# A change to a kernel

A Trainium2 kernel in Tile for eight cores. Each change is traced through the code before it is run; then its result is given, and at the end why.

## The inputs

From the reference program:

~~~python
kernel_name = 'mk_seq_postln_d1_jaxref_r8_8c2ba1'
~~~

The reference program's inputs, by name, type and shape, before any split over the cores:

~~~text
L0_attn_tokens: bfloat16 [8, 512, 128]
L0_attn_norm_w: bfloat16 [128]
L0_attn_Wq: bfloat16 [128, 1024]
L0_attn_Wkv: bfloat16 [128, 2048]
L0_attn_Wo: bfloat16 [1024, 128]
L0_attn_q_gamma: bfloat16 [16, 64]
L0_attn_k_gamma: bfloat16 [16, 64]
L0_ffn_rms_w: bfloat16 [128]
L0_ffn_gate_w: bfloat16 [8, 128]
L0_ffn_W1: bfloat16 [8, 128, 512]
L0_ffn_b1: bfloat16 [8, 512]
L0_ffn_W2: bfloat16 [8, 512, 128]
L0_ffn_b2: bfloat16 [8, 128]
~~~

## The kernel

This version passes the check below. Lines that stand in the diff are not repeated here, as marked.

~~~python
import concourse.bass as bass
from concourse import mybir
from concourse.masks import make_identity
F32 = mybir.dt.float32
F16 = mybir.dt.float16
BF16 = mybir.dt.bfloat16
U32 = mybir.dt.uint32
# ... lines 8 to 17 stand in the diff
    nc = tc.nc
    x_d = ins["L0_attn_tokens"]
    out_d = outs[0]
# ... lines 21 to 47 stand in the diff
        nc.sync.dma_start(out=w1[:], in_=ins["L0_ffn_W1"][:, :, :].rearrange("e d f -> d e f"))
        w2 = cp.tile([128, 4, 8, 128], BF16, name="w2")
        for fc in range(4):
            nc.sync.dma_start(
                out=w2[:, fc], in_=ins["L0_ffn_W2"][:, fc * 128 : (fc + 1) * 128, :].rearrange("e p d -> p e d")
            )
        b1 = cp.tile([8, 512], BF16, name="b1")
# ... lines 55 to 176 stand in the diff
            else:
                sts = [ps_s.tile([128, 1024], F32, tag="s", name="st")]
                dst = [sts[0][:, 0:512], sts[0][:, 512:1024]]
            for jb in range(4):
                for h in range(2):
                    pr = slice(h * 64, (h + 1) * 64)
                    nc.tensor.matmul(
                        dst[h][:, jb * ni : (jb + 1) * ni],
                        kn[p][pr, jb * 128 : (jb + 1) * 128],
# ... lines 186 to 197 stand in the diff
                    for jb in range(4):
                        nc.tensor.matmul(
                            po[:, ib, h, :],
                            pe[:, h, jb * ni + ib * 128 : jb * ni + (ib + 1) * 128],
                            vaug[:, jb, 2 * p + h, :],
                            start=(jb == 0), stop=(jb == 3),
                        )
            rec = wp.tile([128, nib, 2], F32, tag="rec", name="rec")
            nc.vector.reciprocal(rec[:], po[:, :, :, 64])
            for ib in range(nib):
                nc.vector.tensor_tensor(
                    a_sb[ib0 + ib][:, p * 128 : (p + 1) * 128].rearrange("p (h d) -> p h d", h=2),
                    po[:, ib, :, 0:64],
# ... lines 211 to 323 stand in the diff
            src = y_out[:, ib0 : ib0 + nib].rearrange("p b d -> p (b d)")
            dst = gath[ci]
            with tc.collective(replica_groups=[list(range(8))], shared_outs=[dst[:]], sems=1) as cc:
# ... lines 327 to 350 stand in the diff
~~~

## The check

Each version is built for the chip and then run in the instruction-level simulator with its race detector on. The run must end, and the outputs must be finite and agree with the reference within bounds. A version can fail by a data race, a semaphore race, a deadlock, NaN or inf, wrong values, a read of memory that it has not written, or a refusal by the build. The simulator fills memory that was never written with NaN and refuses most reads of bytes that still belong to an earlier tile. Tile gives a tile its slot at its first write; tiles of one tag take their slots in the order in which the code first writes them, while other ready work may be reordered; a deadlock over slots is found when the kernel is built.

## Change 1, to the kernel above

~~~diff
--- before.py
+++ after.py
@@ -8,10 +8,11 @@
 ALU = mybir.AluOpType
 ACTF = mybir.ActivationFunctionType
 AX = mybir.AxisListType
+ET = mybir.EngineType
 H = 16
-DH = 64
 NP = 8
 SHIFT = -0.75
+NSQ = 3
 def input_shard_spec():
     return {"L0_attn_tokens": (("core_a", "core_b", "hbm"), None, None)}
 def kernel(tc, ins, outs):
@@ -21,27 +22,31 @@
     with (
         tc.sbuf_pool(name="const", bufs=1) as cp,
         tc.sbuf_pool(name="work", bufs=2) as wp,
+        tc.sbuf_pool(name="work4", bufs=5) as w4,
         tc.sbuf_pool(name="big", bufs=3) as bp,
         tc.psum_pool(name="ps_s", bufs=2) as ps_s,
         tc.psum_pool(name="ps_o", bufs=1) as ps_o,
         tc.psum_pool(name="ps_m", bufs=3) as ps_m,
     ):
+        def mtile(shape, dt=F32):
+            return ps_m.tile(shape, dt, tag="m", name="m")
         x_bf = cp.tile([128, 4, 128], BF16, name="x_bf")
-        nc.sync.dma_start(out=x_bf[:], in_=x_d[0].rearrange("(b p) d -> p b d", p=128))
-        wq = cp.tile([128, 1024], BF16, name="wq")
-        wkv = cp.tile([128, 2048], BF16, name="wkv")
-        nc.scalar.dma_start(out=wkv[:, 0:1024], in_=ins["L0_attn_Wkv"][:, 0:1024])
-        nc.sync.dma_start(out=wq[:], in_=ins["L0_attn_Wq"][:, :])
+        nc.sync.dma_start(out=x_bf[:], in_=x_d[0].rearrange("(p b) d -> p b d", b=4))
+        nwc = cp.tile([128, 1], BF16, name="nwc")
+        nc.scalar.dma_start(out=nwc[:], in_=ins["L0_attn_norm_w"][:, None])
+        wqk = cp.tile([128, 2, 1024], BF16, name="wqk")
+        nc.sync.dma_start(out=wqk[:, 1], in_=ins["L0_attn_Wkv"][:, 0:1024])
+        nc.scalar.dma_start(out=wqk[:, 0], in_=ins["L0_attn_Wq"][:, :])
         rows = cp.tile([32, 128], BF16, name="rows")
         nc.gpsimd.memset(rows[:], 0.0)
         qg = ins["L0_attn_q_gamma"][:, :].rearrange("(p t) d -> p (t d)", t=2)
         kg = ins["L0_attn_k_gamma"][:, :].rearrange("(p t) d -> p (t d)", t=2)
-        nc.scalar.dma_start(out=rows[0:8, :], in_=qg)
-        nc.scalar.dma_start(out=rows[8:16, :], in_=kg)
-        nc.scalar.dma_start(out=rows[16:17, :], in_=ins["L0_attn_norm_w"][None, :])
-        nc.scalar.dma_start(out=rows[17:18, :], in_=ins["L0_ffn_rms_w"][None, :])
-        nc.scalar.dma_start(out=rows[18:26, :], in_=ins["L0_ffn_gate_w"][:, :])
-        nc.sync.dma_start(out=wkv[:, 1024:2048], in_=ins["L0_attn_Wkv"][:, 1024:2048])
+        nc.sync.dma_start(out=rows[0:8, :], in_=qg)
+        nc.sync.dma_start(out=rows[8:16, :], in_=kg)
+        nc.sync.dma_start(out=rows[17:18, :], in_=ins["L0_ffn_rms_w"][None, :])
+        nc.sync.dma_start(out=rows[18:26, :], in_=ins["L0_ffn_gate_w"][:, :])
+        wv = cp.tile([128, 1024], BF16, name="wv")
+        nc.sync.dma_start(out=wv[:], in_=ins["L0_attn_Wkv"][:, 1024:2048])
         wo = cp.tile([128, NP, 128], BF16, name="wo")
         nc.sync.dma_start(out=wo[:], in_=ins["L0_attn_Wo"][:, :].rearrange("(p k) d -> k p d", k=128))
         w1 = cp.tile([128, 8, 512], BF16, name="w1")
@@ -55,122 +60,113 @@
         nc.sync.dma_start(out=b1[:], in_=ins["L0_ffn_b1"][:, :])
         b2 = cp.tile([8, 128], BF16, name="b2")
         nc.sync.dma_start(out=b2[:], in_=ins["L0_ffn_b2"][:, :])
+        junk = cp.tile([128, 512], BF16, name="junk")
+        nc.vector.memset(junk[:], 0.0)
         idf = cp.tile([128, 128], F32, name="idf")
         make_identity(nc, idf[:])
         idh = cp.tile([128, 128], F16, name="idh")
-        nc.vector.tensor_copy(idh[:], idf[:])
         idb = cp.tile([128, 128], BF16, name="idb")
-        nc.vector.tensor_copy(idb[:], idf[:])
         bones = cp.tile([128, 2], BF16, name="bones")
-        nc.vector.memset(bones[:], 0.0)
-        nc.vector.memset(bones[0:64, 0:1], 1.0)
-        nc.vector.memset(bones[64:128, 1:2], 1.0)
         nhalf = cp.tile([128, 16], F32, name="nhalf")
         nc.vector.memset(nhalf[:], -0.5)
         shift = cp.tile([128, 1], F32, name="shift")
         nc.vector.memset(shift[:], SHIFT)
         iota8 = cp.tile([128, 8], F32, name="iota8")
         nc.gpsimd.iota(iota8[:], pattern=[[1, 8]], base=0, channel_multiplier=0, allow_small_or_imprecise_dtypes=True)
-        selq = cp.tile([8, 128], BF16, name="selq")
-        selk = cp.tile([8, 128], BF16, name="selk")
-        psel = ps_m.tile([128, 512], F32, tag="m", name="psel")
-        hm = cp.tile([128, 16], F32, name="hm")
-        nc.vector.memset(hm[:], 0.0)
-        for off in (0, 4):
-            nc.vector.memset(hm[0:64, off : off + 1], 1.0)
-            nc.vector.memset(hm[64:128, off + 1 : off + 2], 1.0)
-            nc.vector.memset(hm[0:64, 8 + off + 2 : 8 + off + 3], 1.0)
-            nc.vector.memset(hm[64:128, 8 + off + 3 : 8 + off + 4], 1.0)
-        nc.tensor.transpose(psel[0:8, 0:128], hm[:, 0:8], idf[:])
-        nc.tensor.transpose(psel[0:8, 128:256], hm[:, 8:16], idf[:])
-        nc.vector.tensor_copy(selq[:], psel[0:8, 0:128])
-        nc.vector.tensor_copy(selk[:], psel[0:8, 128:256])
-        pcol = ps_m.tile([128, 32], BF16, tag="m", name="pcol")
-        nc.tensor.transpose(pcol[:], rows[:], idb[0:32, 0:32])
-        cols = cp.tile([128, 32], F32, name="cols")
-        nc.vector.tensor_copy(cols[:], pcol[:])
-        nw = cols[:, 16:17]
-        rw = cols[:, 17:18]
-        gk1 = cp.tile([128, 8], F32, name="gk1")
-        nc.vector.tensor_scalar(gk1[:], cols[:, 8:16], 1.0, 64.0 / 50.0, ALU.add, ALU.mult)
-        G = cp.tile([128, 8], F32, name="G")
-        nc.vector.scalar_tensor_tensor(G[:], cols[:, 0:8], 1.0, gk1[:], ALU.add, ALU.mult)
-        gw = cp.tile([128, 8], F32, name="gw")
-        nc.vector.tensor_scalar(gw[:], cols[:, 18:26], rw, None, ALU.mult)
-        xsq = wp.tile([128, 4, 128], F32, name="xsq")
-        nc.vector.tensor_tensor(xsq[:], x_bf[:], x_bf[:], ALU.mult)
-        ssx = wp.tile([128, 4], F32, name="ssx")
-        nc.vector.tensor_reduce(ssx[:], xsq[:], AX.X, ALU.add)
-        nc.vector.tensor_scalar(ssx[:], ssx[:], 1.0 / 128.0, 1.1920928955078125e-07, ALU.mult, ALU.add)
-        rx = wp.tile([128, 4], F32, name="rx")
-        nc.gpsimd.tensor_tensor(rx[:], ssx[:], nhalf[:, 0:4], ALU.pow)
-        xr = wp.tile([128, 4, 128], F16, name="xr")
-        pxt = ps_m.tile([128, 512], F16, tag="m", name="pxt")
-        for b in range(4):
-            nc.vector.tensor_scalar(xr[:, b], x_bf[:, b], rx[:, b : b + 1], None, ALU.mult)
-            nc.tensor.transpose(pxt[:, b * 128 : (b + 1) * 128], xr[:, b], idh[:])
-        xnT = cp.tile([128, 512], F16, name="xnT")
-        nc.vector.tensor_scalar(xnT[:], pxt[:], nw, None, ALU.mult)
+        nc.vector.memset(bones[:], 0.0)
+        nc.vector.memset(bones[0:64, 0:1], 1.0)
+        nc.vector.memset(bones[64:128, 1:2], 1.0)
         vaug = cp.tile([128, 4, H, 65], F16, name="vaug")
-        nc.gpsimd.memset(vaug[:, :, :, 64:65], 1.0)
         qn = [cp.tile([128, 512], F16, name=f"qn{p}") for p in range(NP)]
         kn = [cp.tile([128, 512], F16, name=f"kn{p}") for p in range(NP)]
-        def prep(p):
-            raws = []
-            pss = ps_m.tile([128, 2, 4, 2], F32, tag="m", name="pss")
-            for t, w in ((0, wq), (1, wkv)):
-                pp = ps_m.tile([128, 512], F32, tag="m", name="pp")
-                nc.tensor.matmul(pp[:], w[:, p * 128 : (p + 1) * 128], xnT[:], start=True, stop=True)
-                raw = wp.tile([128, 512], F16, tag=f"raw{t}", name="raw")
-                if p < 2 and t == 0:
-                    nc.scalar.copy(raw[:], pp[:])
+        a_sb = [cp.tile([128, 1024], F16, name=f"a{i}") for i in range(4)]
+        aT = [cp.tile([128, NP, 128], F16, name=f"aT{i}") for i in range(4)]
+        y_out = cp.tile([128, 4, 128], BF16, name="y_out")
+        wqkf = cp.tile([128, 2, 1024], F16, name="wqkf")
+        wvf = cp.tile([128, 1024], F16, name="wvf")
+        nwf = cp.tile([128, 1], F32, name="nwf")
+        xT = cp.tile([128, 512], BF16, name="xT")
+        ms = cp.tile([128, 4], F32, name="ms")
+        mse = cp.tile([128, 4], F32, name="mse")
+        g4 = cp.tile([128, 4], F32, name="g4")
+        rx = cp.tile([128, 4], F32, name="rx")
+        cols = cp.tile([128, 32], F32, name="cols")
+        gk1 = cp.tile([128, 8], F32, name="gk1")
+        G = cp.tile([128, 8], F32, name="G")
+        gw = cp.tile([128, 8], F32, name="gw")
+        rw = cols[:, 17:18]
+        xc = cp.tile([128, 4, 128], F32, name="xc")
+        nmx = cp.tile([128, 4], F32, name="nmx")
+        woc = cp.tile([128, NP, 128], F16, name="woc")
+        wom = cp.tile([128, NP], F32, name="wom")
+        raws = {}
+        sqs = {}
+        rss = {}
+        def A1(p, act_sq):
+            for t in (1, 0):
+                pp = mtile([128, 512])
+                nc.tensor.matmul(pp[:], wqkf[:, t, p * 128 : (p + 1) * 128], xT[:], start=True, stop=True)
+                raw = w4.tile([128, 512], F32, tag=f"raw{t}", name="raw")
+                sq = wp.tile([128, 512], BF16, tag=f"sq{t}", name="sq")
+                if act_sq:
+                    nc.scalar.activation(sq[:], pp[:], ACTF.Square)
+                nc.vector.tensor_copy(raw[:], pp[:])
+                if not act_sq:
+                    if t == 1:
+                        nc.gpsimd.tensor_tensor(sq[:], raw[:], raw[:], ALU.mult)
+                    else:
+                        nc.vector.tensor_tensor(sq[:], raw[:], raw[:], ALU.mult)
+                raws[p, t] = raw
+                sqs[p, t] = sq
+        def A2(p, use_sqrt):
+            pss = mtile([128, 2, 4, 2])
+            for t in (1, 0):
+                for b in range(4):
+                    nc.tensor.matmul(
+                        pss[:, t, b, :], sqs[p, t][:, b * 128 : (b + 1) * 128], bones[:], start=True, stop=True
+                    )
+            gs = wp.tile([128, 2, 4, 2], F32, tag="gs", name="gs")
+            gsq = g4[:].unsqueeze(2).to_broadcast([128, 4, 2])
+            nc.vector.tensor_tensor(gs[:], pss[:], gsq.unsqueeze(1).to_broadcast([128, 2, 4, 2]), ALU.max)
+            rs = w4.tile([128, 2, 4, 2], F32, tag="rs", name="rs")
+            if use_sqrt:
+                nc.scalar.activation(gs[:], gs[:], ACTF.Sqrt)
+                nc.vector.reciprocal(rs[:], gs[:])
+            else:
+                nc.gpsimd.tensor_tensor(
+                    rs[:].rearrange("p t b h -> p (t b h)"), gs[:].rearrange("p t b h -> p (t b h)"), nhalf[:], ALU.pow
+                )
+            rss[p] = rs
+        def B(p):
+            rs = rss[p]
+            for t in (1, 0):
+                pb = mtile([128, 512])
+                for b in range(4):
+                    nc.tensor.transpose(
+                        pb[:, b * 128 : (b + 1) * 128], rs[:, t, b, :].unsqueeze(2).to_broadcast([128, 2, 64]), idf[:]
+                    )
+                if t == 1:
+                    nc.vector.tensor_tensor(kn[p][:], raws[p, 1][:], pb[:], ALU.mult)
                 else:
-                    nc.vector.tensor_copy(raw[:], pp[:])
-                sq = wp.tile([128, 512], BF16, tag=f"sq{t}", name="sq")
-                if t == 0:
-                    nc.vector.tensor_tensor(sq[:], raw[:], raw[:], ALU.mult)
-                else:
-                    nc.gpsimd.tensor_tensor(sq[:], raw[:], raw[:], ALU.mult)
-                for b in range(4):
-                    nc.tensor.matmul(pss[:, t, b, :], sq[:, b * 128 : (b + 1) * 128], bones[:], start=True, stop=True)
-                raws.append(raw)
-            gs = wp.tile([128, 4, 2, 2], F32, tag="gs", name="gs")
-            nc.vector.tensor_scalar(gs[:], pss[:].rearrange("p t b h -> p b t h"), 1e-24, None, ALU.max)
-            rs = wp.tile([128, 4, 4], F32, tag="rs", name="rs")
-            nc.gpsimd.tensor_tensor(
-                rs[:].rearrange("p a b -> p (a b)"), gs[:].rearrange("p b t h -> p (b t h)"), nhalf[:], ALU.pow
+                    nc.vector.scalar_tensor_tensor(
+                        qn[p][:], raws[p, 0][:], G[:, p : p + 1], pb[:], ALU.mult, ALU.mult
+                    )
+        def V(b, c, eng):
+            pv = mtile([128, 512])
+            nc.tensor.matmul(
+                pv[:], xT[:, b * 128 : (b + 1) * 128], wvf[:, c * 512 : (c + 1) * 512], start=True, stop=True
             )
-            hl = wp.tile([128, 4, 2, 4], BF16, tag="hl", name="hl")
-            nc.vector.tensor_copy(hl[:, :, 0], rs[:])
-            nc.vector.tensor_tensor(hl[:, :, 1], rs[:], hl[:, :, 0], ALU.subtract)
-            prt = ps_m.tile([8, 512], BF16, tag="m", name="prt")
-            for b in range(4):
-                nc.tensor.transpose(prt[:, b * 128 : (b + 1) * 128], hl[:, b].rearrange("p a b -> p (a b)"), idb[:])
-            rT = wp.tile([8, 512], BF16, tag="rT", name="rT")
-            nc.vector.tensor_copy(rT[:], prt[:])
-            pbq = ps_m.tile([128, 512], F32, tag="m", name="pbq")
-            nc.tensor.matmul(pbq[:], selq[:], rT[:], start=True, stop=True)
-            nc.vector.scalar_tensor_tensor(qn[p][:], raws[0][:], G[:, p : p + 1], pbq[:], ALU.mult, ALU.mult)
-            pbk = ps_m.tile([128, 512], F32, tag="m", name="pbk")
-            nc.tensor.matmul(pbk[:], selk[:], rT[:], start=True, stop=True)
-            nc.vector.tensor_tensor(kn[p][:], raws[1][:], pbk[:], ALU.mult)
-        def vproj():
-            for b in range(4):
-                for c in range(2):
-                    pv = ps_m.tile([128, 512], F32, tag="m", name="pv")
-                    nc.tensor.matmul(
-                        pv[:], xnT[:, b * 128 : (b + 1) * 128], wkv[:, 1024 + c * 512 : 1024 + (c + 1) * 512],
-                        start=True, stop=True,
-                    )
-                    nc.scalar.copy(
-                        vaug[:, b, c * 8 : (c + 1) * 8, 0:64], pv[:].rearrange("p (h d) -> p h d", d=64)
-                    )
-        a_sb = [cp.tile([128, 1024], F16, name=f"a{i}") for i in range(4)]
-        def attn_pair(p, ib0, nib):
+            dst = vaug[:, b, c * 8 : (c + 1) * 8, 0:64]
+            src = pv[:].rearrange("p (h d) -> p h d", d=64)
+            if eng == "act":
+                nc.scalar.activation(dst, src, ACTF.Copy, scale=rx[:, b : b + 1])
+            else:
+                nc.vector.tensor_scalar(dst, src, rx[:, b : b + 1], None, ALU.mult)
+        STS = {}
+        PES = {}
+        def S(p, ib0, nib):
             ni = nib * 128
             q0 = ib0 * 128
-            tt = bp.tile([128, 2, 4 * ni], F16, tag="tt", name="tt")
-            pe = bp.tile([128, 2, 4 * ni], F16, tag="pe", name="pe")
             if nib == 2:
                 sts = [ps_s.tile([128, 1024], F32, tag="s", name="st") for _ in range(2)]
                 dst = [sts[0][:], sts[1][:]]
@@ -186,12 +182,22 @@
                         qn[p][pr, q0 : q0 + ni],
                         start=True, stop=True,
                     )
+            STS[p, ib0] = sts
+        def T(p, ib0, nib):
+            ni = nib * 128
+            tt = bp.tile([128, 2, 4 * ni], F16, tag="tt", name="tt")
+            pe = bp.tile([128, 2, 4 * ni], F16, tag="pe", name="pe")
+            sts = STS[p, ib0]
             if nib == 2:
                 for h in range(2):
-                    nc.scalar.activation(tt[:, h], dst[h], ACTF.Tanh)
+                    nc.scalar.activation(tt[:, h], sts[h][:], ACTF.Tanh)
             else:
                 nc.scalar.activation(tt[:].rearrange("p a b -> p (a b)"), sts[0][:], ACTF.Tanh)
             nc.scalar.activation(pe[:], tt[:], ACTF.Exp, bias=shift[:], scale=6.25)
+            PES[p, ib0] = pe
+        def PV(p, ib0, nib):
+            ni = nib * 128
+            pe = PES[p, ib0]
             po = ps_o.tile([128, nib, 2, 65], F32, tag="o", name="po")
             for ib in range(nib):
                 for h in range(2):
@@ -211,113 +217,131 @@
                     rec[:, ib, :].unsqueeze(2).to_broadcast([128, 2, 64]),
                     ALU.mult,
                 )
-        y_out = cp.tile([128, 4, 128], BF16, name="y_out")
+        def AT(p, ib0, nib):
+            pt = mtile([128, nib, 128], F16)
+            for ib in range(nib):
+                nc.tensor.transpose(pt[:, ib], a_sb[ib0 + ib][:, p * 128 : (p + 1) * 128], idh[:])
+            for ib in range(nib):
+                nc.vector.tensor_copy(aT[ib0 + ib][:, p], pt[:, ib])
         def post(ib):
-            aT = wp.tile([128, NP, 128], F16, tag="aT", name="aT")
-            for g in range(2):
-                pt = ps_m.tile([128, 4, 128], F16, tag="m", name="pt")
-                for k in range(4):
-                    p = g * 4 + k
-                    nc.tensor.transpose(pt[:, k], a_sb[ib][:, p * 128 : (p + 1) * 128], idh[:])
-                nc.vector.tensor_copy(aT[:, g * 4 : (g + 1) * 4], pt[:])
-            pw = ps_m.tile([128, 128], F32, tag="m", name="pw")
+            pw = mtile([128, 128])
             for p in range(NP):
-                nc.tensor.matmul(pw[:], aT[:, p], wo[:, p], start=(p == 0), stop=(p == NP - 1))
-            z = wp.tile([128, 128], F32, tag="z", name="z")
-            nc.vector.tensor_tensor(z[:], pw[:], x_bf[:, ib], ALU.add)
+                nc.tensor.matmul(pw[:], aT[ib][:, p], woc[:, p], start=(p == 0), stop=(p == NP - 1))
+            zc = wp.tile([128, 128], F32, tag="zc", name="zc")
+            nc.vector.tensor_tensor(zc[:], pw[:], xc[:, ib], ALU.add)
+            yield
+            pz = mtile([128, 128])
+            nc.tensor.transpose(pz[:], zc[:], idf[:])
             st6 = wp.tile([128, 6], F32, tag="st6", name="st6")
-            nc.vector.bn_stats(st6[:], z[:])
+            nc.vector.bn_stats(st6[:], zc[:])
             mv = wp.tile([128, 2], F32, tag="mv", name="mv")
             nc.vector.bn_aggr(mv[:], st6[:])
+            zT = wp.tile([128, 128], F32, tag="zT", name="zT")
+            nc.vector.tensor_copy(zT[:], pz[:])
             pin = wp.tile([128, 2], F32, tag="pin", name="pin")
             nc.vector.tensor_scalar(pin[:, 0:1], mv[:, 1:2], 1e-5, None, ALU.add)
             nc.vector.tensor_scalar(pin[:, 1:2], mv[:, 1:2], 1.0 + 1e-6, 1e-11, ALU.mult, ALU.add)
             rst = wp.tile([128, 2], F32, tag="rst", name="rst")
             nc.gpsimd.tensor_tensor(rst[:], pin[:], nhalf[:, 0:2], ALU.pow)
-            x1s = wp.tile([128, 128], F32, tag="x1s", name="x1s")
-            nc.vector.tensor_scalar(x1s[:], z[:], mv[:, 0:1], rst[:, 1:2], ALU.subtract, ALU.mult)
-            x1 = wp.tile([128, 128], F32, tag="x1", name="x1")
-            nc.vector.tensor_scalar(x1[:], z[:], mv[:, 0:1], rst[:, 0:1], ALU.subtract, ALU.mult)
-            px = ps_m.tile([128, 128], F32, tag="m", name="px")
-            nc.tensor.transpose(px[:], x1s[:], idf[:])
-            xt = wp.tile([128, 128], F32, tag="xt", name="xt")
-            nc.vector.tensor_copy(xt[:], px[:])
+            yield
+            pl = mtile([128, 8])
+            nc.tensor.matmul(pl[:], zT[:], gw[:], start=True, stop=True)
             xw = wp.tile([128, 128], BF16, tag="xw", name="xw")
-            nc.vector.tensor_scalar(xw[:], xt[:], rw, None, ALU.mult)
-            pl = ps_m.tile([128, 8], F32, tag="m", name="pl")
-            nc.tensor.matmul(pl[:], xt[:], gw[:], start=True, stop=True)
+            nc.vector.tensor_scalar(xw[:], zT[:], rw, None, ALU.mult)
+            mx = wp.tile([128, 8], F32, tag="mx", name="mx")
+            nc.vector.max(mx[:], pl[:])
             lg = wp.tile([128, 8], F32, tag="lg", name="lg")
             nc.vector.tensor_copy(lg[:], pl[:])
-            mx = wp.tile([128, 8], F32, tag="mx", name="mx")
-            nc.vector.max(mx[:], lg[:])
             ix = wp.tile([128, 8], U32, tag="ix", name="ix")
-            nc.vector.max_index(ix[:], mx[:], lg[:])
-            ixf = wp.tile([128, 1], F32, tag="ixf", name="ixf")
-            nc.vector.tensor_copy(ixf[:], ix[:, 0:1])
+            nc.vector.max_index(ix[:], mx[:], pl[:])
             mk = wp.tile([128, 8], BF16, tag="mk", name="mk")
-            nc.vector.tensor_scalar(mk[:], iota8[:], ixf[:], None, ALU.is_equal)
-            mkf = wp.tile([128, 8], F32, tag="mkf", name="mkf")
-            nc.vector.tensor_scalar(mkf[:], iota8[:], ixf[:], None, ALU.is_equal)
+            nc.vector.tensor_scalar(mk[:], iota8[:], ix[:, 0:1], None, ALU.is_equal)
+            mks = wp.tile([128, 8], BF16, tag="mks", name="mks")
+            nc.vector.tensor_scalar(mks[:], mk[:], rst[:, 1:2], None, ALU.mult)
             nm = wp.tile([128, 1], F32, tag="nm", name="nm")
-            nc.vector.tensor_scalar(nm[:], mx[:, 0:1], -1.0, None, ALU.mult)
-            ex = wp.tile([128, 8], F32, tag="ex", name="ex")
-            se = wp.tile([128, 1], F32, tag="se", name="se")
-            nc.scalar.activation(ex[:], lg[:], ACTF.Exp, bias=nm[:], accum_out=se[:])
-            sc = wp.tile([128, 1], F32, tag="sc", name="sc")
-            nc.vector.reciprocal(sc[:], se[:])
-            pm = ps_m.tile([8, 128], BF16, tag="m", name="pm")
+            nc.vector.tensor_scalar(nm[:], mx[:, 0:1], rst[:, 1:2], -1.0, ALU.mult, ALU.mult)
+            yield
+            pbs = []
+            for g in range(2):
+                pb = mtile([128, 4, 128])
+                for k in range(4):
+                    e = g * 4 + k
+                    nc.tensor.matmul(
+                        pb[:, k], mks[:, e : e + 1].to_broadcast([128, 128]), idb[:], start=True, stop=True
+                    )
+                pbs.append(pb)
+            xm = wp.tile([128, 8, 128], BF16, tag="xm", name="xm")
+            for g in range(2):
+                nc.vector.tensor_tensor(
+                    xm[:, g * 4 : (g + 1) * 4], pbs[g][:], xw[:].unsqueeze(1).to_broadcast([128, 4, 128]), ALU.mult
+                )
+            pm = mtile([8, 128], BF16)
             nc.tensor.transpose(pm[:], mk[:], idb[:])
             mT = wp.tile([8, 128], BF16, tag="mT", name="mT")
             nc.vector.tensor_copy(mT[:], pm[:])
-            xm = wp.tile([128, 8, 128], BF16, tag="xm", name="xm")
+            ex = wp.tile([128, 8], F32, tag="ex", name="ex")
+            se = wp.tile([128, 1], F32, tag="se", name="se")
+            nc.scalar.activation(ex[:], lg[:], ACTF.Exp, bias=nm[:], scale=rst[:, 1:2], accum_out=se[:])
+            yield
+            ph = mtile([128, 4, 128])
+            for e in range(8):
+                for fc in range(4):
+                    nc.tensor.matmul(
+                        ph[:, fc], w1[:, e, fc * 128 : (fc + 1) * 128], xm[:, e],
+                        start=(e == 0 and fc == 0), stop=False, skip_group_check=True,
+                    )
+                if e == 3:
+                    yield
+            for fc in range(4):
+                nc.tensor.matmul(
+                    ph[:, fc], b1[:, fc * 128 : (fc + 1) * 128], mT[:],
+                    start=False, stop=(fc == 3), skip_group_check=True,
+                )
+            pbb = mtile([128, 128])
+            nc.tensor.matmul(pbb[:], mT[:], b2[:], start=True, stop=True)
+            sc = wp.tile([128, 1], F32, tag="sc", name="sc")
+            nc.vector.reciprocal(sc[:], se[:])
+            scm = wp.tile([128, 8], F32, tag="scm", name="scm")
+            nc.vector.tensor_scalar(scm[:], mk[:], sc[:], 0.5, ALU.mult, ALU.mult)
+            x1 = wp.tile([128, 128], F32, tag="x1", name="x1")
+            nc.vector.tensor_scalar(x1[:], zc[:], rst[:, 0:1], None, ALU.mult)
+            yb = w4.tile([128, 128], F32, tag="yb", name="yb")
+            nc.vector.scalar_tensor_tensor(yb[:], pbb[:], sc[:], x1[:], ALU.mult, ALU.add)
+            th = wp.tile([128, 4, 128], F32, tag="th", name="th")
+            g2 = wp.tile([128, 4, 128], BF16, tag="g2", name="g2")
+            for q in range(2):
+                sl = slice(q * 2, q * 2 + 2)
+                nc.scalar.activation(th[:, sl], ph[:, sl], ACTF.Tanh, scale=0.5)
+            for q in range(2):
+                sl = slice(q * 2, q * 2 + 2)
+                nc.vector.scalar_tensor_tensor(g2[:, sl], th[:, sl], 1.0, ph[:, sl], ALU.add, ALU.mult)
+            yield
             for g in range(2):
-                pb = ps_m.tile([128, 4, 128], F32, tag="m", name="pb")
+                py = mtile([128, 4, 128])
+                for hf in range(2):
+                    for fc in range(4):
+                        e0 = g * 4 + hf * 2
+                        nc.tensor.matmul(
+                            py[:, hf * 2 : hf * 2 + 2].rearrange("p e d -> p (e d)"),
+                            g2[:, fc],
+                            w2[:, fc, e0 : e0 + 2].rearrange("p e d -> p (e d)"),
+                            start=(fc == 0), stop=(fc == 3),
+                        )
                 for k in range(4):
                     e = g * 4 + k
-                    nc.tensor.matmul(
-                        pb[:, k], idb[0:8, e : e + 1].to_broadcast([8, 128]), mT[:], start=True, stop=True
-                    )
-                nc.vector.tensor_tensor(
-                    xm[:, g * 4 : (g + 1) * 4], pb[:], xw[:].unsqueeze(1).to_broadcast([128, 4, 128]), ALU.mult
-                )
-            ph = ps_m.tile([128, 4, 128], F32, tag="m", name="ph")
-            for fc in range(4):
-                for e in range(8):
-                    nc.tensor.matmul(
-                        ph[:, fc], w1[:, e, fc * 128 : (fc + 1) * 128], xm[:, e], start=(e == 0), stop=False
-                    )
-                nc.tensor.matmul(ph[:, fc], b1[:, fc * 128 : (fc + 1) * 128], mT[:], start=False, stop=True)
-            th = wp.tile([128, 4, 128], F32, tag="th", name="th")
-            nc.scalar.activation(th[:], ph[:], ACTF.Tanh, scale=0.5)
-            g2 = wp.tile([128, 4, 128], BF16, tag="g2", name="g2")
-            nc.vector.scalar_tensor_tensor(g2[:], th[:], 1.0, ph[:], ALU.add, ALU.mult)
-            pbb = ps_m.tile([128, 128], F32, tag="m", name="pbb")
-            nc.tensor.matmul(pbb[:], mT[:], b2[:], start=True, stop=True)
-            yb = wp.tile([128, 128], F32, tag="yb", name="yb")
-            nc.vector.scalar_tensor_tensor(yb[:], pbb[:], sc[:], x1[:], ALU.mult, ALU.add)
-            scm = wp.tile([128, 8], F32, tag="scm", name="scm")
-            nc.vector.tensor_scalar(scm[:], mkf[:], sc[:], 0.5, ALU.mult, ALU.mult)
-            for g in range(2):
-                py = ps_m.tile([128, 4, 128], F32, tag="m", name="py")
-                for fc in range(4):
-                    nc.tensor.matmul(
-                        py[:].rearrange("p e d -> p (e d)"),
-                        g2[:, fc],
-                        w2[:, fc, g * 4 : (g + 1) * 4].rearrange("p e d -> p (e d)"),
-                        start=(fc == 0), stop=(fc == 3),
-                    )
-                for k in range(4):
-                    e = g * 4 + k
-                    yb2 = wp.tile([128, 128], F32, tag="yb", name="yb2")
+                    yb2 = w4.tile([128, 128], F32, tag="yb", name="yb2")
                     nc.vector.scalar_tensor_tensor(yb2[:], py[:, k], scm[:, e : e + 1], yb[:], ALU.mult, ALU.add)
                     yb = yb2
-            nc.vector.bn_stats(st6[:], yb[:])
+                yield
+            st7 = wp.tile([128, 6], F32, tag="st7", name="st7")
+            nc.vector.bn_stats(st7[:], yb[:])
             mv2 = wp.tile([128, 2], F32, tag="mv2", name="mv2")
-            nc.vector.bn_aggr(mv2[:], st6[:])
+            nc.vector.bn_aggr(mv2[:], st7[:])
             pin2 = wp.tile([128, 1], F32, tag="pin2", name="pin2")
             nc.vector.tensor_scalar(pin2[:], mv2[:, 1:2], 1e-5, None, ALU.add)
             rst2 = wp.tile([128, 1], F32, tag="rst2", name="rst2")
             nc.gpsimd.tensor_tensor(rst2[:], pin2[:], nhalf[:, 0:1], ALU.pow)
+            yield
             nc.vector.tensor_scalar(y_out[:, ib], yb[:], mv2[:, 0:1], rst2[:], ALU.subtract, ALU.mult)
         gath = [cp.tile([128, 8, n * 128], BF16, name=f"gath{i}") for i, n in enumerate((2, 1, 1))]
         def send(ci, ib0, nib):
@@ -327,24 +351,108 @@
                 (recv,) = cc.sems
                 cc.remote_dma_broadcast_einops(dst[:], src, remote_sem=recv, repeat="R p f -> S p R f")
                 cc.wait_inc(recv, 16, acquire=[dst[:]])
-            for b in range(nib):
-                nc.sync.dma_start(
-                    out=out_d[:, (ib0 + b) * 128 : (ib0 + b + 1) * 128, :].rearrange("r p d -> p r d"),
-                    in_=dst[:, :, b * 128 : (b + 1) * 128],
-                )
-        for p in range(NP):
-            prep(p)
-            if p == 0:
-                vproj()
-            attn_pair(p, 0, 2)
-        post(0)
-        post(1)
+            nc.sync.dma_start(
+                out=out_d[:, :, :].rearrange("r (p b) d -> p r b d", b=4)[:, :, ib0 : ib0 + nib, :],
+                in_=dst[:].rearrange("p r (b d) -> p r b d", d=128),
+            )
+        with tc.manual_schedule(engines={ET.PE, ET.Activation, ET.DVE, ET.Pool}):
+            nc.scalar.activation(ms[:, 0:1], shift[:], ACTF.Sqrt, bias=1.0, scale=0.0)
+            pj = mtile([128, 512])
+            for i in range(7):
+                nc.tensor.matmul(pj[:], junk[:, 0:128], junk[:], start=True, stop=True)
+            nc.vector.tensor_copy(idb[:], idf[:])
+            pxt = mtile([128, 512], BF16)
+            for b in range(4):
+                nc.tensor.transpose(pxt[:, b * 128 : (b + 1) * 128], x_bf[:, b], idb[:])
+            xsqj = wp.tile([128, 128], F32, tag="xsqj", name="xsqj")
+            for b in range(4):
+                nc.scalar.activation(xsqj[:], x_bf[:, b], ACTF.Square, accum_out=ms[:, b : b + 1])
+            nc.vector.tensor_copy(nwf[:], nwc[:])
+            nc.vector.tensor_copy(xT[:], pxt[:])
+            nc.vector.tensor_scalar(wqkf[:, 1, 0:512], wqk[:, 1, 0:512], nwf[:], None, ALU.mult)
+            nc.vector.tensor_scalar(wqkf[:, 0, 0:512], wqk[:, 0, 0:512], nwf[:], None, ALU.mult)
+            nc.vector.tensor_scalar(mse[:], ms[:], 1.0 / 128.0, 1.1920928955078125e-07, ALU.mult, ALU.add)
+            nc.vector.tensor_scalar(g4[:], mse[:], 1e-24, None, ALU.mult)
+            nc.vector.tensor_copy(idh[:], idf[:])
+            nc.gpsimd.tensor_tensor(rx[:], mse[:], nhalf[:, 0:4], ALU.pow)
+            nc.gpsimd.memset(vaug[:, :, :, 64:65], 1.0)
+            A1(0, True)
+            A2(0, True)
+            pcol = mtile([128, 32], BF16)
+            nc.tensor.transpose(pcol[:], rows[:], idb[0:32, 0:32])
+            nc.vector.tensor_copy(cols[:], pcol[:])
+            nc.vector.tensor_scalar(gk1[:], cols[:, 8:16], 1.0, 64.0 / 50.0, ALU.add, ALU.mult)
+            nc.vector.scalar_tensor_tensor(G[:], cols[:, 0:8], 1.0, gk1[:], ALU.add, ALU.mult)
+            A1(1, True)
+            B(0)
+            S(0, 0, 2)
+            A2(1, True)
+            A1(2, True)
+            nc.vector.tensor_scalar(wvf[:], wv[:], nwf[:], None, ALU.mult)
+            B(1)
+            A2(2, True)
+            for i in range(4):
+                V(i // 2, i % 2, "act")
+            T(0, 0, 2)
+            for i in range(4, 8):
+                V(i // 2, i % 2, "dve")
+            nc.vector.tensor_scalar(wqkf[:, 1, 512:1024], wqk[:, 1, 512:1024], nwf[:], None, ALU.mult)
+            nc.vector.tensor_scalar(wqkf[:, 0, 512:1024], wqk[:, 0, 512:1024], nwf[:], None, ALU.mult)
+            nc.vector.tensor_scalar(gw[:], cols[:, 18:26], rw, None, ALU.mult)
+            steps = [(p, 0, 2) for p in range(NP)] + [(p, 2, 1) for p in range(NP)] + [(p, 3, 1) for p in range(NP)]
+            a1 = NSQ
+            gens = []
+            def adv(n):
+                for _ in range(n):
+                    if gens:
+                        try:
+                            next(gens[0])
+                        except StopIteration:
+                            gens.pop(0)
+                        else:
+                            gens.append(gens.pop(0))
+            for i, st in enumerate(steps):
+                if i > 0:
+                    T(*st)
+                if i + 1 < len(steps):
+                    S(*steps[i + 1])
+                if i > 0:
+                    AT(*steps[i - 1])
+                    if i == NP:
+                        gens += [post(0), post(1)]
+                    if i == 2 * NP:
+                        gens += [post(2)]
+                if i < NP:
+                    if i + 2 < NP:
+                        if i + 2 >= NSQ:
+                            pass
+                    if NSQ + i < NP:
+                        A1(NSQ + i, False)
+                    if i + 2 < NP:
+                        B(i + 2)
+                    PV(*st)
+                    if NSQ + i < NP:
+                        A2(NSQ + i, False)
+                    if i == 4:
+                        nc.vector.tensor_reduce(nmx[:], x_bf[:], AX.X, ALU.add)
+                        nc.vector.tensor_scalar(nmx[:], nmx[:], 1.0 / 128.0, None, ALU.mult)
+                        nc.gpsimd.tensor_tensor(
+                            xc[:], x_bf[:], nmx[:].unsqueeze(2).to_broadcast([128, 4, 128]), ALU.subtract
+                        )
+                    if i == 5:
+                        nc.vector.tensor_reduce(wom[:], wo[:], AX.X, ALU.add)
+                        nc.vector.tensor_scalar(wom[:], wom[:], 1.0 / 128.0, None, ALU.mult)
+                        nc.gpsimd.tensor_tensor(
+                            woc[:], wo[:], wom[:].unsqueeze(2).to_broadcast([128, NP, 128]), ALU.subtract
+                        )
+                else:
+                    adv(2)
+                    PV(*st)
+            AT(*steps[-1])
+            while gens:
+                adv(1)
+            for _ in post(3):
+                pass
         send(0, 0, 2)
-        for p in range(NP):
-            attn_pair(p, 2, 1)
-        post(2)
         send(1, 2, 1)
-        for p in range(NP):
-            attn_pair(p, 3, 1)
-        post(3)
         send(2, 3, 1)
~~~

### Trace

1. Inventory, in diff order.
 - Constants: `DH` goes, `ET` and `NSQ = 3` come.
 - Pools: `w4` with 5 buffers, `mtile` on tag "m" (3 PSUM slots).
 - Loads: tokens as `(p b)`, `nwc`, `wqk`, `wv`; `rows[16]` is no longer loaded.
 - Constants: `junk` added, `bones` moved; `selq`, `selk`, `hm` gone.
 - `prep` and `vproj` become `A1`, `A2`, `B`, `V`; attention becomes `S`, `T`, `PV`, and the transposes of `post` become `AT`.
 - `post` becomes a generator; `zc`, `woc`, `mks` replace `z`, `wo`, `x1s`.
 - The output DMA follows `(p b)`; all compute except the first memsets, `make_identity` and the `iota` goes under `tc.manual_schedule`, and the sends follow it.

2. Token order. `x_bf[p, b]` holds token 4p+b, where it held 128b+p. Does every user agree? The transposes give `xT[:, b*128+p]`, and `ms[:, b]`, `rx[:, b]`, `vaug[:, b]` and `y_out[:, b]` share the index. The output view `"r (p b) d -> p r b d"` sliced at `ib0` places `[p, b]` at row 4p+b. The printed attention has no mask, so key order is free. The order is consistent.

3. Normalisation. `xT` is raw x and `nwf` is folded into `wqkf` and `wvf`. V needs the row scale, and `V` applies `rx[:, b:b+1]` on token partitions. Q and K are divided by their own norms, so the row scale cancels. The old floor 1e-24 on normalised squares becomes `g4 = mse * 1e-24`, the same bound multiplied by the mean square. The values match apart from rounding.

4. Are folded weights written before use? The first fold covers columns 0:512, thus p = 0..3. `A1(0..2)` and `A1(3)` at i=0 read within it. `A1(4)` at i=1 reads columns 512:640, written by the second fold before the loop. `wvf` is written before the first `V`. `rows[16]` is zero from the memset, and `cols[:, 16]` has no reader. `ms[:, 0:1]` is first given sqrt(1) as a table warm-up, then overwritten by the `accum_out` of b=0. All have writers.

5. `A2` and `B`. `pss[:, t, b, :]` is token by head, from `sq` block b against `bones`. Each of 16 tiny groups has one matmul, so `first_mm` clearing the bank's bits loses nothing; the Trainium skill's PSUM page says data stays. `gs` and `rs` are both `[t, b, h]`, so flattening to 16 for `nhalf` aligns. `B` transposes `rs[:, t, b, :]` spread over 64, giving row h*64+d and column token: the layout of `raw`. The transposed source is a `[128, 2, 64]` view with step 0 in its last dim; dim 0 alone gives the partitions, so the chip's operand rule holds. Whether the builder takes its 3-D shape is not printed.

6. PSUM space. `ps_s` 2 × 4 KiB = 4 banks, `ps_o` 1, `ps_m` 3: eight. Does `S` starve? S(0) takes both slots; T(0) is issued before S(1) at i=0, and later T(i) always precedes S(i+1). The tanh reads free the slots in time. A middle trip, i=8, needs one slot only; the last, i=23, has no further S.

7. Tag "m" under interleaving. `post` yields nine times, so each of post(0) and post(1) takes ten advances. At i=8..15 each gets one per trip. At i=11 a segment takes two `pb` and one `pm`; `xm` reads both `pb` earlier on DVE, so slots return before the next generator. At i=12 `ph` of post(0) and of post(1) are held across yields: two slots of three. At i=13 `AT(12)` needs one, read out by DVE copies; then `pbb` takes that freed slot. Could a strict rotation assign `pbb` the slot of `ph`, whose release follows `yb` on DVE? Slots come from a free pool, so the copied-out slot serves. The third slot is always returned by already issued work.

8. Other live ranges. `yb` in `w4`: at i=13 two tiles are live. post(0) at i=14 writes four `yb2`, each after its predecessor's last read becomes near; peak is three of five, and post(1) likewise. `zc`, `rst`, `mk`, `xw`, `scm` have two buffers for two generators. post(2) starts its first segment at i=17, when post(0) and post(1) have passed their sixth segment, the last reader of `zc`. It finishes in the drain loop, then post(3) runs. `raw` peaks near three per tag of five.

9. The `ph` group. `start=(e == 0 and fc == 0)` clears bits of the whole 2 KiB bank once. The fc=1..3 matmuls of e=0 meet clear bits and overwrite; e=1..7 and `b1` add. The yield after e=3 keeps the bank, since `ph` still has later accessors. `py` runs two groups in turn, hf=0 finished before hf=1 clears, so no partial is lost.

10. Router arithmetic. `woc` and `xc` are centred over the 128 outputs, so `zc` is z minus its mean and `mv` mean is unused. Logits stay unscaled; a positive `rst` leaves the argmax alone, and `Exp` uses scale `rst` with bias `-mx*rst`. `mks` carries `rst` into the broadcast mask in bf16; `xm` was already bf16, so the added rounding is about 2^-9. The broadcast matmul gives `mks[j]` on every row.

11. Operands. `ix[:, 0:1]` is now a U32 pointer scalar; the Vector page states that any 1, 2 or 4-byte dtype is converted on load. `max` and `max_index` read `pl` from PSUM, allowed for VectorE. Each tensor_tensor has at most one PSUM input. GpSimd operations touch only SBUF. ACT `Copy` takes a per-partition scale. `pj` is never read, and its writes come from memset `junk`.

12. Ordering. `AT(i-1)` precedes `PV(i)` on PE and needs only DVE products issued earlier. AT(7) precedes post(0) at i=8, AT(15) precedes post(2), and the last AT precedes post(3). `woc` and `xc` are issued at i=5 and i=4. ACT, DVE and Pool dependencies all point to earlier text. The sends follow all of `y_out`. No backward edge appears.

13. Forecast: no fault follows from the printed lines. The riskiest access is the `pbb` allocation beside two held `ph`, closed by `nc.vector.tensor_copy(aT[ib0 + ib][:, p], pt[:, ib])` freeing the third slot. Left over is builder acceptance of the broadcast transpose and integer scalar. A pass is expected.

Verdict before the run: it passes the check (chance of passing: 72 in 100).

### Result

The version was refused by the build.

~~~text
AssertionError: matmul: the stationary operand (lhsT) lowers to [[16, 128], [1, 2], [0, 64]], which must be a [K, M] pattern with exactly one free dimension (got 3 dims including the partition dim); slice or rearrange lhsT so its free dims merge (the compiler back end: "RHS AP can only have one free dimension")
~~~

## Trying a fix

The message refuses a stationary operand of three dims. In `B`, `rs[:, t, b, :].unsqueeze(2).to_broadcast([128, 2, 64])` is the transpose's data and so its lhsT. A row of `rs` holds 2*4*2 = 16 elements, hence [16, 128]; the two heads give [1, 2] and the spread gives [0, 64]. Steps 1 and 0 cannot merge. Step 5 left this acceptance open; the change set it off by replacing the selector matmuls with this transpose. A repair must supply 128 columns under one step. Writing the spread into SBUF once per `B` does so and keeps one full-width transpose per block, whereas a split by head would need outputs starting at partition 64. The other printed stationary operands, `mks[:, e : e + 1].to_broadcast([128, 128])` included, have one free dim.

~~~diff
--- before.py
+++ after.py
@@ -140,9 +140,14 @@
         def B(p):
             rs = rss[p]
+            rb = wp.tile([128, 1024], F32, tag="rb", name="rb")
+            nc.vector.tensor_copy(
+                rb[:].rearrange("p (g d) -> p g d", d=64),
+                rs[:].rearrange("p t b h -> p (t b h)").unsqueeze(2).to_broadcast([128, 16, 64]),
+            )
             for t in (1, 0):
                 pb = mtile([128, 512])
                 for b in range(4):
                     nc.tensor.transpose(
-                        pb[:, b * 128 : (b + 1) * 128], rs[:, t, b, :].unsqueeze(2).to_broadcast([128, 2, 64]), idf[:]
+                        pb[:, b * 128 : (b + 1) * 128], rb[:, (t * 4 + b) * 128 : (t * 4 + b + 1) * 128], idf[:]
                     )
                 if t == 1:
~~~

Each transpose now reads 128 adjacent fp32 columns, block t*4+b, with head h at columns h*64 onward, so the values are unchanged. `rb` adds 4 KiB in two buffers, 8 KiB per partition, within the roughly 208 KiB usable. The copy follows the writer of `rs`, and its slot returns after transposes already issued. The main remaining risk is a build rule hidden behind this one, such as the U32 scalar `ix[:, 0:1]`. Chance of passing: 66 in 100.

The patched version gave wrong values.

~~~text
AssertionError: relative error 2.024730e-02 > 2e-2
assert 0.020247296499353938 < 0.02
~~~

### A second try, on top of the first

The build fault is gone: the patched version ran to its end, and values that it had hidden now show, 0.020247 against a bound of 0.02. The excess is about 1.2 %, and no printed index or layout is found wrong, so rounding is the likely cause; the message does not locate it. The change brought one coarse rounding: `mks` stores `rst[:, 1:2]` in BF16, about 2^-9, where `x1s` applied it in F32. It multiplies `xw`, also BF16, and `xm` and `g2` round again. Upstream, BF16 `sq` feeds the norms and hence the router's choice, where a near tie can turn. A repair can keep more bits. F16 for `mks`, `xm` and `g2`, and F32 for `xw`, `sq` and `bones`, does that without undoing the restructuring.

~~~diff
--- before.py
+++ after.py
@@ -67,5 +67,5 @@
         idh = cp.tile([128, 128], F16, name="idh")
         idb = cp.tile([128, 128], BF16, name="idb")
-        bones = cp.tile([128, 2], BF16, name="bones")
+        bones = cp.tile([128, 2], F32, name="bones")
         nhalf = cp.tile([128, 16], F32, name="nhalf")
         nc.vector.memset(nhalf[:], -0.5)
@@ -108,5 +108,5 @@
                 nc.tensor.matmul(pp[:], wqkf[:, t, p * 128 : (p + 1) * 128], xT[:], start=True, stop=True)
                 raw = w4.tile([128, 512], F32, tag=f"raw{t}", name="raw")
-                sq = wp.tile([128, 512], BF16, tag=f"sq{t}", name="sq")
+                sq = wp.tile([128, 512], F32, tag=f"sq{t}", name="sq")
                 if act_sq:
                     nc.scalar.activation(sq[:], pp[:], ACTF.Square)
@@ -252,5 +252,5 @@
             pl = mtile([128, 8])
             nc.tensor.matmul(pl[:], zT[:], gw[:], start=True, stop=True)
-            xw = wp.tile([128, 128], BF16, tag="xw", name="xw")
+            xw = wp.tile([128, 128], F32, tag="xw", name="xw")
             nc.vector.tensor_scalar(xw[:], zT[:], rw, None, ALU.mult)
             mx = wp.tile([128, 8], F32, tag="mx", name="mx")
@@ -262,5 +262,5 @@
             mk = wp.tile([128, 8], BF16, tag="mk", name="mk")
             nc.vector.tensor_scalar(mk[:], iota8[:], ix[:, 0:1], None, ALU.is_equal)
-            mks = wp.tile([128, 8], BF16, tag="mks", name="mks")
+            mks = wp.tile([128, 8], F16, tag="mks", name="mks")
             nc.vector.tensor_scalar(mks[:], mk[:], rst[:, 1:2], None, ALU.mult)
             nm = wp.tile([128, 1], F32, tag="nm", name="nm")
@@ -273,8 +273,8 @@
                     e = g * 4 + k
                     nc.tensor.matmul(
-                        pb[:, k], mks[:, e : e + 1].to_broadcast([128, 128]), idb[:], start=True, stop=True
+                        pb[:, k], mks[:, e : e + 1].to_broadcast([128, 128]), idh[:], start=True, stop=True
                     )
                 pbs.append(pb)
-            xm = wp.tile([128, 8, 128], BF16, tag="xm", name="xm")
+            xm = wp.tile([128, 8, 128], F16, tag="xm", name="xm")
             for g in range(2):
                 nc.vector.tensor_tensor(
@@ -314,5 +314,5 @@
             nc.vector.scalar_tensor_tensor(yb[:], pbb[:], sc[:], x1[:], ALU.mult, ALU.add)
             th = wp.tile([128, 4, 128], F32, tag="th", name="th")
-            g2 = wp.tile([128, 4, 128], BF16, tag="g2", name="g2")
+            g2 = wp.tile([128, 4, 128], F16, tag="g2", name="g2")
             for q in range(2):
                 sl = slice(q * 2, q * 2 + 2)
~~~

The excess over the bound is small, and the patch cuts the rounding of `mks`, `xm` and `g2` eightfold and that of `xw` and `sq` further. The F16 operands meet BF16 weights, a mix that `A1` already uses, and the added SBUF is about 5 KiB per partition. F16 overflow is unlikely at normalised magnitudes. The risk is that a few near ties in the router, decided by noise elsewhere, carry most of the error; then the result may stay on either side. Chance of passing: 50 in 100.

The patched version passed the check.

The run confirms that both edits together pass; the patched version was not run on a chip. Copying the spread into `rb` cures the refusal for the check, at 8 KiB and a DVE copy per `B`. Its "must supply 128 columns under one step" asks too much: one free dimension per operand suffices. The second edit changes only dtypes and the identity to match, so the excess does depend on rounding; which of its seven changed lines mattered, and whether near ties did, is unproven. The change brought two coarse roundings, not one: `xm` used to hold a BF16 `xw` times 0 or 1, which is exact, and now it rounds the product with `mks`. `sq`, `xw` and `g2` were BF16 before the change too, so the edit also removes rounding that the change did not bring, and it gives up the BF16 choice for all five stores.

## Why change 1 failed

The Trainium skill's TensorE page says that a PE transpose is a matmul with the data as one operand and identity as the other, `out = in.T @ identity`. The data is therefore bound by the builder's rule for `lhsT`. Before the change, `hl[:, b].rearrange("p a b -> p (a b)")` was flattened before its transpose, and the selector matmuls did the spreading.

The second failure has another rule: values must agree within the bound, and each narrower store that rounds spends part of it. The first patched version exceeded it slightly, and storing five intermediates more finely, with `bones` to match, brought it below. The runs do not divide the error among `mks`, `xw`, `xm`, `g2` and `sq`, nor show whether a router choice turned. The crossing is small, so they show a thin margin and not one wrong line.

On a chip. The build refuses this version, so no program exists and nothing reaches a chip.

The trace in hindsight. Step 5 went wrong. It found the place and the shape, then set them aside with "dim 0 alone gives the partitions, so the chip's operand rule holds". That rule concerns where partitions come from, not how many free dimensions a stationary operand may have. Builder acceptance was carried into step 13 as a residue. The step also miscounts `A2`: two values of `t` and four of `b` make 8 groups of two columns, not 16 groups.

Steps 3 and 10 noted rounding without adding it up against the bound. Step 10 also undercounts it: `xm` was BF16 before, but its store lost nothing while the mask was 0 or 1, so the scaled mask adds a rounding in `xm` beside the one in `mks`. The second run showed that this was a risk of its own, which step 13 does not list.

Step 8 also erred: post(2) does not finish in the drain loop. It gets one advance at each of i=17 and i=18 and two at each of i=19..22, ten in all, so the drain loop finds `gens` empty. Each `raw` tag holds at most two live tiles, not near three, since `B(p)` follows `A1(p + 1)` and precedes `A1(p + 2)`. Step 7 was likewise loose: at i=13 post(0) and post(1) both ask for `pbb`, while only one is discussed.

To carry over. When a broadcast view becomes the data of a PE transpose or the `lhsT` of a matmul, write out its [step, count] pairs and check that the free ones merge into one; a step-1 pair followed by a step-0 pair does not. A build refusal also hides the values, so weigh the roundings that a change adds against the bound.
